# A change to a kernel

A Trainium2 kernel in raw Bass. Each change is traced through the code before it is run; then its result is given, and at the end why.

## The inputs

From the reference program:

~~~python
kernel_name = 'mk_macaron_d2_jaxref_r8_d09a91'
~~~

The reference program's inputs, by name, type and shape:

~~~text
L0_attn_x: float32 [2, 1024, 128]
L0_attn_W_Q: float32 [128, 128]
L0_attn_W_K: float32 [128, 128]
L0_attn_W_V: float32 [128, 128]
L0_attn_W_O: float32 [128, 128]
L0_ffn_Wg: float32 [128, 8]
L0_ffn_W_in: float32 [8, 128, 512]
L0_ffn_W_out: float32 [8, 256, 128]
L1_attn_ln1_g: float32 [128]
L1_attn_ln1_b: float32 [128]
L1_attn_in_W: float32 [128, 256]
L1_attn_in_b: float32 [256]
L1_attn_dw_W: float32 [128, 1, 3]
L1_attn_dw_b: float32 [128]
L1_attn_dt_W: float32 [128, 128]
L1_attn_dt_b: float32 [128]
L1_attn_b_W: float32 [128, 128]
L1_attn_b_b: float32 [128]
L1_attn_c_W: float32 [128, 128]
L1_attn_c_b: float32 [128]
L1_attn_a_log: float32 [128]
L1_attn_d_skip: float32 [128]
L1_attn_out_W: float32 [128, 128]
L1_attn_out_b: float32 [128]
L1_attn_ln2_g: float32 [128]
L1_attn_ln2_b: float32 [128]
L1_attn_f1_W: float32 [128, 256]
L1_attn_f1_b: float32 [256]
L1_attn_f2_W: float32 [256, 128]
L1_attn_f2_b: float32 [128]
L1_ffn_w_ln1: float32 [128]
L1_ffn_Wq: float32 [128, 1024]
L1_ffn_Wkva: float32 [128, 48]
L1_ffn_Wkvb: float32 [16, 512]
L1_ffn_Wo: float32 [1024, 128]
L1_ffn_w_ln2: float32 [128]
L1_ffn_Wgate: float32 [128, 8]
L1_ffn_expert_bias: float32 [8]
L1_ffn_Wg: float32 [8, 128, 64]
L1_ffn_Wu: float32 [8, 128, 64]
L1_ffn_Wd: float32 [8, 64, 128]
L1_ffn_sWg: float32 [1, 128, 64]
L1_ffn_sWu: float32 [1, 128, 64]
L1_ffn_sWd: float32 [1, 64, 128]
~~~

## The kernel

This version passes the check below. Parts that the changes do not touch are left out, as marked.

~~~python
import functools
from contextlib import ExitStack
import numpy as np
import concourse.bass as bass
from concourse import mybir
F32 = mybir.dt.float32
F16 = mybir.dt.float16
BF16 = mybir.dt.bfloat16
ALU = mybir.AluOpType
ACT = mybir.ActivationFunctionType
AX = mybir.AxisListType
P = 128
B, S, D = 2, 1024, 128
T = B * S
TT = 512
NT = T // TT
NTT = T // P
H = 16
QUAD = 4
NQ = H // QUAD
NN = B * NQ
KT = S // P
HD0 = D // H
E = 8
F0 = 256
CAP = -(-2 * T * 5 // (E * 4))
ROPE, NOPE, LAT = 32, 32, 16
I1 = 64
EPS = 1e-5
BIG = 1e30
CROW = 48
SLOPE_PIECES = 3
def diagonal_steps(base, both):
    return ([((p, base, 0, 512),) for p in range(2)]
            + [((p, base + 1, 0, 384), (p, base + 3, 384, 128)) for p in range(2)]
            + [((0, base + 2, 0, 256), (1, base + 2, 256, 256))])
SCORES = tuple(tuple([((p, kt, 0, 512),) for kt in range(4 * ph) for p in range(2)] + diagonal_steps(4 * ph, ph))
               for ph in range(2))
def unit_steps(ph):
    q = 4 * ph
    return tuple([tuple((p, q + i, q + i, 1, i * P, 0) for i in range(4)) for p in range(2)]
                 + [((p, q + 1, q, 1, 0, 1), (p, q + 3, q, 3, P, 1)) for p in range(2)]
                 + [tuple((p, q + 2, q, 2, 256 * p, 1) for p in range(2))]
                 + [((p, i, 0, 4, 0, 2),) for i in range(4, 4 * ph + 4) if ph for p in range(2)])
UNITS = (unit_steps(0), unit_steps(1))
def group_of_step(ph, i):
    return min(i // 2, len(SCORES[ph]) // 2)
NGRP = tuple(len(x) // 2 + 1 for x in SCORES)
def group_pieces(ph, g):
    return [(kt, off if g < NGRP[ph] - 1 else 0, w) for p, kt, off, w in SCORES[ph][2 * g] if p == 0]
def masked(ph, g):
    return g >= NGRP[ph] - 3
NG = sum(NGRP)
NPR = 4
def group(n, ph, g):
    return n * NG + ph * NGRP[0] + g
class Plan:
    COST = {"turn": 0.2, "sel": 0.95, "proj": 0.95, "ev": 0.6, "ln": 0.6, "rx": 0.6, "m4": 0.25, "ct": 0.25,
# ... lines 59 to 62 left out
    LAND = {"crow": 2.2, "send": 2.5, "put": 3.0, "kput": 2.5}
    def __init__(self, latent):
        self.latent = latent
        self.needs, self.streams, self.frees = {}, {}, {}
        self.build()
        self.simulate()
    def add(self, eng, stream, task, *needs):
        self.needs[task] = [x for x in needs if x is not None]
        self.streams.setdefault((eng, stream), []).append(task)
        return task
# ... lines 73 to 115 left out
    def prologue_plain(self):
        add = self.add
        for b in range(B):
            for w in range(2):
                q = add("PE", "pre", ("qk", b, w))
                h = add("ACT", "pre", ("qkh", b, w), q)
                self.frees[q] = [h, add("DVE", "pre", ("qkl", b, w), h)]
            v = add("PE", "pre", ("val", b))
            self.frees[v] = [add("ACT", "pre", ("vc", b), v)]
            add("SP", "put", ("send", b), ("qkl", b, 1))
            for m in range(b * NQ, b * NQ + NQ):
                add("SP", "put", ("put", m), ("send", b), ("put", m - 2) if m >= 2 else None)
# ... lines 128 to 167 left out
    def group_before(g):
        if g < 0:
            return None
        n, g = divmod(g, NG)
        return (n, 0, g) if g < NGRP[0] else (n, 1, g - NGRP[0])
    @staticmethod
    def phase_before(n, ph, kind):
        return (kind, n, 0) if ph else (kind, n - 1, 1) if n else None
# ... lines 176 to 200 left out
    MODE = {"sc": 1, "un": 1, "pv": 2}
# ... lines 202 to 307 left out
def plan_of(latent):
    return Plan(latent)
def build_program(nc, a, out):
    with ExitStack() as ctx:
        def sb(name, shape, dt=F32):
            return ctx.enter_context(nc.sbuf_tensor(name, shape, dt))
        def sem(name):
            return ctx.enter_context(nc.semaphore(name))
        XT = sb("XT", [P, T])
        XN = sb("XN", [P, T])
        YA = sb("YA", [P, T])
        QS = sb("QS", [P, H, S], F16)
        KS = sb("KS", [P, H, S], F16)
        PR = sb("PR", [P, NPR, QUAD, TT])
        VS = sb("VS", [P, 2, KT, QUAD, 32])
        OS = sb("OS", [P, S])
        ON = sb("ON", [P, S])
        RX = sb("RX", [P, S])
        HL = sb("HL", [P, 4, T], F16)
        WM = sb("WM", [P, 6144])
# ... lines 328 to 331 left out
        HLw = HL[:, :, :].rearrange("p a t -> p (a t)").bitcast(F32)
        w_in = WM[:, 0:4096].rearrange("p (e f) -> p e f", e=E)
        w_out = WM[:, 4096:6144].rearrange("p (e c o) -> p e c o", e=E, c=2)
        at = [0]
        def wm(n):
            at[0] += n
            assert at[0] <= 6144
            return WM[:, at[0] - n:at[0]]
# ... lines 340 to 343 left out
        w_gate1 = wm(9 * I1)
        w_up1 = wm(9 * I1)
        w_down1 = wm(5 * P).rearrange("p (g o) -> p g o", g=5)
# ... lines 347 to 368 left out
        epsc = sb("epsc", [P, 5])
        BM = sb("BM", [P, 2, 2, 2, 4, 3])
        M4 = sb("M4", [P, 2, 16])
        CT = sb("CT", [16, 2, P], F16)
# ... lines 373 to 375 left out
        def pr_part(o, n):
            return PRf[:, o:o + n]
        NSQ = pr_part(0, 2048).rearrange("p (a t) -> p a t", a=NT)
        NRS = pr_part(2048, 4096).rearrange("p (a b t) -> p a b t", a=NT, b=2)
        GB = pr_part(0, 8192).rearrange("p (a e t) -> p a e t", a=2, e=E)
        GE0 = HLw[:, 0:1536].rearrange("p (a t) -> p a t", a=3)
        HF = HLw[:, 1536:2560].rearrange("p (a t) -> p a t", a=2)
        HH = HLw[:, 2560:3328].bitcast(F16).rearrange("p (a t) -> p a t", a=3)
        HQ = HLw[:, 3328:4096].bitcast(F16).rearrange("p (a t) -> p a t", a=3)
        XH, XL = (YA[:, :].bitcast(F16)[:, i * T:(i + 1) * T] for i in range(2))
        QSh = QS[:, :, :].rearrange("p h s -> p (h s)")
        WIH, WIL = (QSh[:, i * 4096:(i + 1) * 4096].rearrange("p (e f) -> p e f", e=E) for i in range(2))
        WOH, WOL = (QSh[:, 8192 + i * 2048:10240 + i * 2048].rearrange("p (e c o) -> p e c o", e=E, c=2)
                    for i in range(2))
        WGUH, WGUL = (QSh[:, i * 1152:(i + 1) * 1152].rearrange("p (w f) -> p w f", w=2) for i in range(2))
        WDH, WDL = (QSh[:, 2304 + i * 640:2944 + i * 640].rearrange("p (g o) -> p g o", g=5) for i in range(2))
        V0 = YA[:, :].rearrange("p (i c) -> p i c", i=NTT)
        KSh = KS[:, :, :].rearrange("p h s -> p (h s)")
        XQH, XQL = (KSh[:, i:i + T] for i in (4 * S, 4 * S + T))
        WQH, WQL = (KSh[:, 12 * S + i * 1536:12 * S + (i + 1) * 1536].rearrange("p (w m) -> p w m", w=3)
                    for i in range(2))
        BT = sb("BT", [P, 4, TT])
        XP = QSf[:, 0:2 * (S + 2)].rearrange("p (b s) -> p b s", b=B)
        MX = QSf[:, 2560:2560 + T]
        SG = QSf[:, 5120:5120 + T]
# ... lines 401 to 403 left out
        DEC = KSf[:, 3 * T:4 * T]
        ST_ = pr_part(5120, T)
        TMP = BT[:, :, :]
# ... lines 407 to 412 left out
        ps = [ctx.enter_context(nc.psum_tensor(f"ps{i}", [P, 2, TT], F32)) for i in range(4)]
        def bank(i):
            return ps[i // 2][:, i % 2, :]
        OUT, MISC = ps[3][:, 0, :], ps[3][:, 1, :]
        gate_d = nc.dram_tensor("gates", (4, E, T), F32, kind="Internal").ap()
        qk_d = nc.dram_tensor("qk", (B, 2, H, 24, S), F16, kind="Internal").ap()
        q_d = nc.dram_tensor("q", (2, 2, QUAD, 64, S), F16, kind="Internal").ap()
# ... lines 420 to 435 left out
        s_wh, s_wlo = sem("s_wh"), sem("s_wlo")
        s_gg = sem("s_gg")
        s_hf = sem("s_hf")
        s_hh = sem("s_hh")
        s_gb = [sem(f"s_gb{g}") for g in range(4)]
        s_ag, s_ge, s_hid, s_out = sem("s_ag"), sem("s_ge"), sem("s_hid"), sem("s_out")
        s_hg = sem("s_hg")
        s_zero = sem("s_zero")
        s_cdma = sem("s_cdma")
# ... lines 445 to 492 left out
        class Chain:
            def __init__(self, eng, s):
                self.eng, self.s, self.n = eng, s, 0
            def up(self, ins):
                ins.then_inc(self.s, 1)
                self.n = self.n + 1
            def wait(self):
                self.eng.wait_ge(self.s, self.n)
            def link(self, ins):
                self.up(ins)
                self.wait()
# ... lines 504 to 506 left out
        def tsl(t, n=TT):
            return bass.ds(t * n, n)
# ... lines 509 to 527 left out
        N_WFIRST = 16 * 13
        def load_moe_weights(sp):
            sp.dma_start(w_in, a["W_in"].rearrange("e p f -> p e f")).then_inc(s_wm, 16)
            sp.dma_start(w_out, a["W_out"].rearrange("e (c p) o -> p e c o", p=P)).then_inc(s_wm, 16)
        N_CONST = 15
        def pool_const(pool):
# ... lines 534 to 543 left out
            for w in range(2):
                rows = slice(64 * w, 64 * w + 64)
                pool.wait_ge(s_const, 3 * w + 1)
                pool.affine_select(out=idA[rows, :, :], in_=idA[rows, :, :], compare_op=ALU.not_equal, fill=1.0,
                                   base=0, pattern=[[64, 2], [-1, P]], channel_multiplier=1).then_inc(s_const, 1)
                pool.affine_select(out=maskA[rows, :, :], in_=maskA[rows, :, :], compare_op=ALU.is_ge, fill=-BIG,
                                   base=0, pattern=[[64, 2], [-1, P]], channel_multiplier=1).then_inc(s_const, 1)
                pool.affine_select(out=maskB[rows, :, :], in_=maskB[rows, :, :], compare_op=ALU.is_ge, fill=-BIG,
                                   base=0, pattern=[[-64, 2], [1, P]], channel_multiplier=-1).then_inc(s_const, 1)
            pool.wait_ge(s_const, 7)
            pool.affine_select(out=lessall[:, :], in_=lessall[:, :], compare_op=ALU.is_ge, fill=0.0, base=0,
# ... lines 555 to 569 left out
        def pe_load(pe):
            pe.wait_ge(s_const, N_CONST)
            pe.wait_ge(s_x0, 16)
            for i in range(NTT):
                ins = pe.transpose(bank(i // 4)[:, (i % 4) * P:(i % 4 + 1) * P],
                                   PRf[:, i * P:(i + 1) * P], identf[:, :])
                if i % 4 == 3:
                    ins.then_inc(s_ld, 1)
        def dve_load(dve):
            for t in range(NT):
                dve.wait_ge(s_ld, t + 1)
                dve.tensor_copy(XT[:, t * TT:(t + 1) * TT], bank(t)).then_inc(s_xup, 1)
        def norm_src(mode):
            return YA if mode in ("rms", "ln2") else XT
        def pe_norm(pe, k, mode, ready):
            src = norm_src(mode)
            pe.wait_ge(*ready)
            for t in range(NT):
                pe.matmul(bank(t), mean_w[:, :], src[:, tsl(t)], start=True, stop=True).then_inc(s_mean, 1)
            for t in range(NT):
                pe.wait_ge(s_sq, 4 * k + t + 1)
                pe.matmul(bank(4 + t), mean_w[:, :], NSQ[:, t, :], start=True, stop=True).then_inc(s_var, 1)
        def dve_norm(dve, k, mode, w=None, b=None, ch=None, prev=None):
            src = norm_src(mode)
            centred = YA if mode == "fused" else XN
            def center(t):
                dve.wait_ge(s_mean, 4 * k + t + 1)
                if mode == "rms":
                    dve.tensor_copy(XN[:, tsl(t)], src[:, tsl(t)]).then_inc(s_xc, 1)
                else:
                    dve.tensor_tensor(centred[:, tsl(t)], src[:, tsl(t)], bank(t), ALU.subtract).then_inc(s_xc, 1)
            def scale(t):
                dve.wait_ge(s_rs, 4 * k + t + 1)
                r = NRS[:, t, 1 if mode == "fused" else 0, :]
                if w is None:
                    dve.tensor_tensor(XN[:, tsl(t)], XN[:, tsl(t)], r, ALU.mult).then_inc(s_xn, 1)
                elif b is None:
                    dve.scalar_tensor_tensor(out=XN[:, tsl(t)], in0=centred[:, tsl(t)], scalar=w, in1=r,
                                             op0=ALU.mult, op1=ALU.mult).then_inc(s_xn, 1)
                else:
                    ch.link(dve.scalar_tensor_tensor(out=XN[:, tsl(t)], in0=centred[:, tsl(t)], scalar=w, in1=r,
                                                     op0=ALU.mult, op1=ALU.mult))
                    dve.tensor_scalar(XN[:, tsl(t)], XN[:, tsl(t)], b, None, ALU.add).then_inc(s_xn, 1)
# ... lines 613 to 615 left out
                scale(t)
        FUSED = (3, 5, 7)
        def act_norm(act, k, mode, ch):
            act.activation(epsc[:, 4:5], epsc[:, 0:1], ACT.Ln)
            sq = YA if mode == "fused" else XN
            for t in range(NT):
                act.wait_ge(s_xc, 4 * k + t + 1)
                act.activation(NSQ[:, t, :], sq[:, tsl(t)], ACT.Square).then_inc(s_sq, 1)
            w = 1 if mode == "fused" else 0
            for t in range(NT):
                act.wait_ge(s_var, 4 * k + t + 1)
                act.activation(NRS[:, t, w, :], bank(4 + t), ACT.Ln, bias=epsc[:, w:w + 1],
                               scale=1.0 + EPS if w else 1.0).then_inc(s_va, 1)
                if w:
                    ch.up(act.copy(NRS[:, t, 0, :], bank(4 + t)))
            for t in range(NT):
                act.wait_ge(s_va, 4 * k + t + 1)
                act.activation(NRS[:, t, w, :], NRS[:, t, w, :], ACT.Exp, scale=-0.5).then_inc(s_rs, 1)
        def act_first_factor(act, ch):
            ch.wait()
            for t in range(NT):
                ch.up(act.activation(NRS[:, t, 0, :], NRS[:, t, 0, :], ACT.Ln, bias=epsc[:, 0:1]))
            ch.wait()
            for t in range(NT):
                act.activation(NRS[:, t, 0, :], NRS[:, t, 0, :], ACT.Exp, scale=-0.5).then_inc(s_r1, 1)
        def pool_first_norm(pool, k):
            pool.wait_ge(s_xn, 4 * (k + 1))
            for t in range(NT):
                pool.wait_ge(s_r1, NT * FUSED.index(k) + t + 1)
                pool.tensor_tensor(YA[:, tsl(t)], YA[:, tsl(t)], NRS[:, t, 0, :], ALU.mult).then_inc(s_y1, 1)
        def pe_router(pe, r, kn, w, cap):
            for i in range(NTT):
# ... lines 648 to 659 left out
        def act_router(act, r):
            act.wait_ge(s_rdv, 3 * r + 1)
            act.activation(rt[:, 1, 0:P], rt[:, 0, 0:P], ACT.Exp).then_inc(s_rac, 1)
        def dve_router(dve, r, cap, ch):
            def v3(i, o=0):
                return rt[:, i, o:o + P].rearrange("p (i e) -> p i e", e=E)
            def over_e(x):
                return x.unsqueeze(2).to_broadcast([P, NTT, E])
# ... lines 668 to 674 left out
            ch.link(dve.tensor_reduce(m[0], lg, AX.X, ALU.max))
            dve.tensor_tensor(v3(0), lg, over_e(m[0]), ALU.subtract).then_inc(s_rdv, 1)
            dve.wait_ge(s_rdv, 3 * r + 1)
            ch.link(dve.scalar_tensor_tensor(out=v3(3), in0=v3(0), scalar=0.0, in1=first,
# ... lines 679 to 690 left out
                def by_e(x):
                    return x.rearrange("p (b e) -> p e b", e=E)
                def eb(x):
                    return x.rearrange("p (e b) -> p e b", e=E)
# ... lines 695 to 739 left out
        def ag_base(r):
            return (0, NT * ST0, 2 * NT * ST0, 2 * NT * ST0 + NT * ST1)[r]
        def pairbank(u, g):
            return bank(2 + 2 * (u % 3) + g)
        W_UP, H_UP = 2.0 ** 8, 2.0 ** 4
        LAG = 3
        def moe_plan(r):
            steps = []
            if r < 2:
                for e in range(E):
                    for c in range(2):
                        fs = [slice(g * F0 + c * P, g * F0 + (c + 1) * P) for g in range(2)]
                        steps.append((P, e, e, [(WIH[:, e, f], WIL[:, e, f]) for f in fs],
                                      (WOH[:, e, c, :], WOL[:, e, c, :])))
                return steps
            for g in range(ST1):
                n = P if g < 4 else I1
                fs = slice(g * P, g * P + n)
                steps.append((n, g, g if g < 4 else None, [(WGUH[:, w, fs], WGUL[:, w, fs]) for w in range(2)],
                              (WDH[0:n, g, :], WDL[0:n, g, :])))
            return steps
        def moe_chunk(r, c):
            if r < 2:
                return [(w_in[:, c, :], WIH[:, c, :], WIL[:, c, :]),
                        (w_out[:, c, :, :], WOH[:, c, :, :], WOL[:, c, :, :])]
            n = P if c < 4 else I1
            fs = slice(c * P, c * P + n)
            return [(w_gate1[:, fs], WGUH[:, 0, fs], WGUL[:, 0, fs]), (w_up1[:, fs], WGUH[:, 1, fs], WGUL[:, 1, fs]),
                    (w_down1[0:n, c, :], WDH[0:n, c, :], WDL[0:n, c, :])]
        def moe_chunks(r):
            return E if r < 2 else ST1
        def chunk_base(r):
            return sum(moe_chunks(i) for i in range(r))
        def moe_schedule(r):
            plan = moe_plan(r)
            per = len(plan)
            each = per // moe_chunks(r)
            rows = []
            for u in range(NT * per):
                t, i = divmod(u, per)
                chunk = i // each + 2
                rows.append((u, t, plan[i], chunk if t == 0 and i % each == 0 and chunk < moe_chunks(r) else None,
                             t + 1 if i == per // 2 and t + 1 < NT else None))
            return rows
        def moe_parts(r):
            return (XH, XL) if r < 2 else (XQH, XQL)
        def pool_moe(pool, r):
            base, per = ag_base(r), len(moe_plan(r))
            for u, t, (n, _, gate, _, _), _, _ in moe_schedule(r):
                if gate is None:
                    pool.memset(epsc[:, 3:4], 0.0).then_inc(s_gg, 1)
                    continue
                pool.wait_ge(s_gb[gate // 2 if r < 2 else gate], 32 * (4 * r + t + 1))
                pool.wait_ge(s_ge, base + u + 1)
                pool.tensor_tensor(GE0[:, u % 3, :], GE0[:, u % 3, :], GB[:, t % 2, gate, :], ALU.mult).then_inc(s_gg, 1)
        def pe_moe(pe, r):
            base, plan = ag_base(r), moe_plan(r)
            per, (xh, xl) = len(plan), moe_parts(r)
            def three(dst, w, x, start, stop):
                pe.matmul(dst, w[0], x[0], start=start, stop=False)
                pe.matmul(dst, w[1], x[0], start=False, stop=False)
                return pe.matmul(dst, w[0], x[1], start=False, stop=stop)
            def out_mm(v):
                t, i = divmod(v, per)
                n, _, _, _, down = plan[i]
                pe.wait_ge(s_hid, base + v + 1)
                if i == 0 and t >= 2:
                    pe.wait_ge(s_xup, xup_base["moe", r] + t - 1)
                three(bank(t % 2), down, (HH[0:n, v % 3, :], HQ[0:n, v % 3, :]), i == 0,
                      i == per - 1).then_inc(s_out, 1)
            pe.wait_ge(s_rdv, 3 * (r + 1))
            pe.wait_ge(s_hg, r + 1)
            for u, t, (n, chunk, _, ws, _), _, _ in moe_schedule(r):
# ... lines 813 to 816 left out
                if u >= 3:
                    pe.wait_ge(s_hf, base + u - 2)
                for g in range(2):
                    ins = three(pairbank(u, g)[0:n, :], ws[g], (xh[:, tsl(t)], xl[:, tsl(t)]), True, True)
                ins.then_inc(s_ag, 1)
                if u >= LAG:
                    out_mm(u - LAG)
            for v in range(NT * per - LAG, NT * per):
                out_mm(v)
        def act_moe(act, r):
            base, plan = ag_base(r), moe_plan(r)
            per, (xh, _) = len(plan), moe_parts(r)
            def weights(c):
                for w, high_, _ in moe_chunk(r, c):
                    ins = act.activation(high_, w, ACT.Copy, scale=W_UP)
                ins.then_inc(s_wh, 1)
            def inputs(t):
                act.copy(xh[:, tsl(t)], XN[:, tsl(t)]).then_inc(s_xh, 1)
            def high(v):
                n = plan[v % per][0]
                act.wait_ge(s_hf, base + v + 1)
                if v >= 3:
                    act.wait_ge(s_out, base + v - 2)
                act.copy(HH[0:n, v % 3, :], HF[0:n, v % 2, :]).then_inc(s_hh, 1)
            act.wait_ge(s_wm if r < 2 else s_wl, 32 if r < 2 else N_WL)
            inputs(0)
            weights(0)
            weights(1)
            for u, t, (n, _, _, _, _), chunk, tile in moe_schedule(r):
                act.wait_ge(s_ag, base + u + 1)
                if u >= 3:
                    act.wait_ge(s_hf, base + u - 2)
                act.activation(GE0[0:n, u % 3, :], pairbank(u, 0)[0:n, :], ACT.Gelu if r < 2 else ACT.Silu,
                               scale=1.0 / W_UP).then_inc(s_ge, 1)
                if u:
                    high(u - 1)
                if chunk is not None:
                    weights(chunk)
                if tile is not None:
                    inputs(tile)
            high(NT * per - 1)
        def dve_moe(dve, r, ch):
            base, plan = ag_base(r), moe_plan(r)
            per, (xh, xl) = len(plan), moe_parts(r)
            def weights(c):
                dve.wait_ge(s_wh, chunk_base(r) + c + 1)
                for w, high_, low_ in moe_chunk(r, c):
                    ins = dve.scalar_tensor_tensor(out=low_, in0=w, scalar=W_UP, in1=high_,
                                                   op0=ALU.mult, op1=ALU.subtract)
                ins.then_inc(s_wlo, 1)
            def inputs(t):
                dve.wait_ge(s_xh, 4 * r + t + 1)
                dve.tensor_tensor(xl[:, tsl(t)], XN[:, tsl(t)], xh[:, tsl(t)], ALU.subtract).then_inc(s_xl, 1)
            def low(v):
                n = plan[v % per][0]
                dve.wait_ge(s_hh, base + v + 1)
                if v >= 3:
                    dve.wait_ge(s_out, base + v - 2)
                dve.tensor_tensor(HQ[0:n, v % 3, :], HF[0:n, v % 2, :], HH[0:n, v % 3, :],
                                  ALU.subtract).then_inc(s_hid, 1)
            def update(t):
                dve.wait_ge(s_out, base + (t + 1) * per)
                down = 1.0 / (W_UP * H_UP)
                if r < 2:
                    dve.scalar_tensor_tensor(out=XT[:, tsl(t)], in0=bank(t % 2), scalar=0.5 * down,
                                             in1=XT[:, tsl(t)], op0=ALU.mult, op1=ALU.add).then_inc(s_xup, 1)
                else:
                    ch.link(dve.scalar_tensor_tensor(out=YA[:, tsl(t)], in0=bank(t % 2), scalar=down,
                                                     in1=YA[:, tsl(t)], op0=ALU.mult, op1=ALU.add))
                    dve.scalar_tensor_tensor(out=XT[:, tsl(t)], in0=YA[:, tsl(t)], scalar=0.5, in1=XT[:, tsl(t)],
                                             op0=ALU.mult, op1=ALU.add).then_inc(s_xup, 1)
            dve.wait_ge(s_wm if r < 2 else s_wl, 32 if r < 2 else N_WL)
            inputs(0)
            weights(0)
            weights(1)
            for u, t, (n, _, _, _, _), chunk, tile in moe_schedule(r):
                dve.wait_ge(s_gg, base + u + 1)
                dve.wait_ge(s_ge, base + u + 1)
                if u >= 2:
                    dve.wait_ge(s_hid, base + u - 1)
                dve.scalar_tensor_tensor(out=HF[0:n, u % 2, :], in0=pairbank(u, 1)[0:n, :], scalar=H_UP / W_UP,
                                         in1=GE0[0:n, u % 3, :], op0=ALU.mult, op1=ALU.mult).then_inc(s_hf, 1)
                if u:
                    low(u - 1)
                if chunk is not None:
                    weights(chunk)
                if tile is not None:
                    inputs(tile)
                if u % per == LAG + 1 and t:
                    update(t - 1)
            low(NT * per - 1)
            update(NT - 1)
        def counter(k):
            pl = plan_of(k > 0)
            first, later = plan_of(False).total, plan_of(True).total
            def count(kind, *args):
                return (pl.count[(kind,) + args] + (first.get(kind, 0) if k else 0)
                        + later.get(kind, 0) * max(k - 1, 0))
            return count
        SC0 = float(np.float32(1.0) / np.sqrt(np.float32(HD0)))
        NORM_OF = (1, 3, 7)
        LASTS = [len(x) - 1 for x in SCORES]
        LASTU = [len(x) - 1 for x in UNITS]
        dest = (XT, YA, YA)
        def crow_value(k, n):
            return 64 * (NN * k + n + 1)
        def stk_value(k, m):
            return 64 * (m // 2 + 1) if k == 0 else 256 + 128 * (k - 1) + 32 * (m // 2 + 1)
        def bnc_value(k, m):
            return 96 if k == 0 else 96 + 256 * (k - 1) + 64 * (m // 2 + 1)
        def q_slots(k, n):
            return 2 * n if k == 0 else 4 * (n % 4)
        def hq(ph):
            return slice(ph * TT, (ph + 1) * TT)
        def two(x):
            return x.rearrange("p (h t) -> p h t", t=TT)
        K_A = (PRf[32:64, 6144:7168], OS[32:64, :])
        K_B = (PRf[32:64, 7168:8192], RX[32:64, :])
# ... lines 935 to 995 left out
        def pe_attn(pe, k, kn):
# ... lines 997 to 1002 left out
            for task in plan.order["PE"]:
# ... lines 1004 to 1012 left out
                elif kind == "un":
                    n, ph, i = args
                    if ph == 0 and i == 0:
# ... lines 1016 to 1018 left out
                        elif n == 0:
                            pe.wait_ge(s_zero, ZERO[0])
                            pe.wait_ge(s_cdma, 96)
                    pe_unit(pe, k, n, ph, i, pair).then_inc(s_un, 1)
# ... lines 1023 to 1089 left out
        def act_attn(act, k, ch):
# ... lines 1091 to 1096 left out
            for task in plan.order["ACT"]:
# ... lines 1098 to 1149 left out
                elif kind == "xqh":
                    t, = args
                    act.copy(XQH[:, tsl(t)], XN[:, tsl(t)]).then_inc(s_xqh, 1)
                elif kind == "kh":
                    b, = args
                    act.wait_ge(s_key, c("key", b))
                    act.copy(two(HL[0:32, b, S:2 * S]), ps[plan.pair[("key", b)]][0:32, :, :]).then_inc(s_kh, 1)
                elif kind == "lath":
                    m, = args
# ... lines 1159 to 1161 left out
                    act.activation(two(HL[:, 2, 0:S]), ps[plan.pair[("bld", m, 2)]][:, :, :], ACT.Copy,
                                   scale=1.0 / W_UP).then_inc(s_lath, 1)
                elif kind == "ffl":
                    t, = args
                    act.activation(NRS[:, t, 0, :], NRS[:, t, 0, :], ACT.Ln, bias=epsc[:, 0:1]).then_inc(s_ffl, 1)
                else:
                    t, = args
                    act.wait_ge(s_ffl, NT * (k - 1) + t + 1)
                    act.activation(NRS[:, t, 0, :], NRS[:, t, 0, :], ACT.Exp, scale=-0.5).then_inc(s_r1, 1)
        def dve_attn(dve, k, ch):
# ... lines 1172 to 1174 left out
            for task in plan.order["DVE"]:
# ... lines 1176 to 1213 left out
                elif kind == "qkl":
# ... lines 1215 to 1217 left out
                    dve.scalar_tensor_tensor(out=two(HL[:, 2 * w + 1, tok]), in0=ps[plan.pair[("qk", b, w)]][:, :, :],
                                             scalar=(SC0, 1.0)[w], in1=two(HL[:, 2 * w, tok]), op0=ALU.mult,
                                             op1=ALU.subtract).then_inc(s_qkl, 1)
                elif kind == "xql":
                    t, = args
                    dve.wait_ge(s_xqh, c("xqh", t))
                    dve.tensor_tensor(XQL[:, tsl(t)], XN[:, tsl(t)], XQH[:, tsl(t)], ALU.subtract).then_inc(s_xqlv, 1)
                elif kind == "wql":
                    dve.wait_ge(s_wqh, k)
# ... lines 1227 to 1238 left out
                elif kind == "kl":
                    b, = args
                    dve.wait_ge(s_kh, c("kh", b))
                    dve.tensor_tensor(two(HL[0:32, 2 + b, S:2 * S]), ps[plan.pair[("key", b)]][0:32, :, :],
                                      two(HL[0:32, b, S:2 * S]), ALU.subtract).then_inc(s_kl, 1)
                elif kind == "bt":
                    m, w = args
# ... lines 1246 to 1253 left out
                elif kind == "rot":
# ... lines 1255 to 1258 left out
                    dve.wait_ge(s_rotv, 3 * k - 1)
                    dve.tensor_tensor(two(HL[:, 1, 0:S]), b0, two(HL[:, 0, 0:S]), ALU.subtract).then_inc(s_rotv, 1)
                else:
                    m, = args
                    dve.wait_ge(s_lath, c("lath", m))
                    dve.scalar_tensor_tensor(out=two(HL[:, 3, 0:S]), in0=ps[plan.pair[("bld", m, 2)]][:, :, :],
                                             scalar=1.0 / W_UP, in1=two(HL[:, 2, 0:S]), op0=ALU.mult,
                                             op1=ALU.subtract).then_inc(s_latl, 1)
            dve.wait_ge(s_add, c("add", NN - 1, 1))
            s_done = s_xup if k == 0 else s_ya
            dve.memset(epsc[:, 2:3], 0.0).then_inc(s_done, 4)
        s_ya = sem("s_ya")
        def rot_value(k, m):
            return 3 * ((NN - 1) * (k - 1) + m)
        ZERO = (H + 6, H + 8)
        def pool_attn_setup(pool, k):
            if k:
                pool.wait_ge(s_xup, setup_after[k])
                pool.memset(V1[:, :, :, :].rearrange("p b a c -> p (b a c)"), 0.0).then_inc(s_zero, 1)
                pool.wait_ge(s_zero, ZERO[1] - 1)
                pool.memset(V1[:, :, :, LAT:LAT + 1].rearrange("p b a c -> p (b a) c"), 1.0).then_inc(s_zero, 1)
                return
            for h in range(H):
                pool.memset(KS[:, h, :].bitcast(F32), 0.0).then_inc(s_zero, 1)
            for h in range(12, H):
                pool.memset(QS[:, h, :].bitcast(F32), 0.0).then_inc(s_zero, 1)
            pool.memset(VS[:, :, :, :, :].rearrange("p n a j c -> p (n a j c)"), 0.0).then_inc(s_zero, 1)
            pool.wait_ge(s_zero, H + 5)
            pool.memset(VS[:, :, :, :, HD0:HD0 + 1].rearrange("p n a j c -> p (n a j) c"), 1.0).then_inc(s_zero, 1)
        def pool_attn(pool, k, ch):
            plan, c = plan_of(k > 0), counter(k)
            if k:
                pool.wait_ge(s_xn, 4 * (NORM_OF[k] + 1))
                fused = NT * FUSED.index(NORM_OF[k])
            else:
                pool.wait_ge(s_zero, ZERO[0])
            for place, task in enumerate(plan.order["POOL"]):
                kind, args = task[0], task[1:]
                before = plan.order["POOL"][place - 1] if place else ("start",)
                if before[0] == "krot":
                    pool.wait_ge(s_krot, 6 * (k - 1) + 3 * (before[1] + 1))
                if kind == "on":
                    n, ph = args
                    pool.wait_ge(s_rx, c("rx", n, ph))
                    if n:
                        pool.wait_ge(s_proj, c("proj", n - 1, ph))
                    pool.tensor_tensor(ON[:, hq(ph)], OS[:, hq(ph)], RX[:, hq(ph)], ALU.mult).then_inc(s_on, 1)
                elif kind == "vs":
                    n, = args
                    pool.wait_ge(s_vc, c("vc", n // NQ))
                    if n >= 2:
                        pool.wait_ge(s_pv, c("pv", n - 2, 1, NGRP[1] - 1))
                    src = V0[:, (n // NQ) * KT:(n // NQ + 1) * KT, (n % NQ) * 32:(n % NQ + 1) * 32]
                    pool.tensor_copy(VS[:, n % 2, :, :, 0:HD0],
                                     src.rearrange("p i (j d) -> p i j d", j=QUAD)).then_inc(s_vs, 1)
                elif kind == "xql":
                    t, = args
                    pool.wait_ge(s_xqh, c("xqh", t))
                    pool.tensor_tensor(XQL[:, tsl(t)], XN[:, tsl(t)], XQH[:, tsl(t)],
                                       ALU.subtract).then_inc(s_xqlp, 1)
                elif kind == "krot":
                    b, = args
                    done = 6 * (k - 1) + 3 * b
                    hi, lo = HL[32:64, b, S:2 * S], HL[32:64, 2 + b, S:2 * S]
                    pool.wait_ge(s_km, c("km", b))
                    if before[0] == "xql":
                        pool.wait_ge(s_xqlp, 2 * (k - 1) + before[1] - 1)
                    elif before[0] == "ffm":
                        pool.wait_ge(s_y1, fused + before[1] + 1)
                    elif before[0] == "rot":
                        pool.wait_ge(s_rot, rot_value(k, before[1]))
                    pool.tensor_tensor(hi, K_A[b], K_B[b], ALU.add).then_inc(s_krot, 1)
                    pool.tensor_tensor(K_A[b], K_A[b], K_B[b], ALU.add).then_inc(s_krot, 1)
                    pool.wait_ge(s_krot, done + 2)
                    pool.tensor_tensor(lo, K_A[b], hi, ALU.subtract).then_inc(s_krot, 1)
                elif kind == "rot":
                    m, = args
                    pool.wait_ge(s_bt, c("bt", m, 1))
                    pool.wait_ge(s_bnc[(m - 1) % 2], bnc_value(k, m - 1))
                    b0, b1 = BT[:, 0:2, :], BT[:, 2:4, :]
                    hi, lo = two(HL[:, 0, 0:S]), two(HL[:, 1, 0:S])
                    pool.tensor_tensor(hi, b0, b1, ALU.add).then_inc(s_rot, 1)
                    pool.tensor_tensor(b0, b0, b1, ALU.add).then_inc(s_rot, 1)
                    pool.wait_ge(s_rot, rot_value(k, m) - 1)
                    pool.tensor_tensor(lo, b0, hi, ALU.subtract).then_inc(s_rot, 1)
                else:
                    t, = args
                    pool.wait_ge(s_r1, fused + t + 1)
                    pool.tensor_tensor(YA[:, tsl(t)], YA[:, tsl(t)], NRS[:, t, 0, :], ALU.mult).then_inc(s_y1, 1)
        def sp_attn_consts(sp):
            sp.wait_ge(s_zero, H + 4)
            for w in range(2):
                sp.dma_start(KS[64 * w + 24:64 * w + 24 + SLOPE_PIECES, :, :], a["kpos"]).then_inc(s_cdma, 16)
                sp.dma_start(KS[64 * w + CROW:64 * w + CROW + 1, :, :], a["neg1"]).then_inc(s_cdma, 16)
        def sp_attn(sp, k):
            plan, c = plan_of(k > 0), counter(k)
            if k == 0:
                sp.wait_ge(s_out, ag_base(1))
                for w in range(2):
                    sp.dma_start(QS[64 * w + 24:64 * w + 24 + SLOPE_PIECES, :, :], a["slopes"][w]).then_inc(s_cdma, 16)
# ... lines 1359 to 1417 left out
        def sp_last_weights(sp):
            sp.wait_ge(s_xup, xup_base["moe", 1] + 4)
            loads = [(cosT, a["cosT"]), (sinT, a["sinT"]), (w_rope, a["w_rope"].rearrange("p (g m) -> p g m", g=NQ)),
                     (w_swap, a["w_swap"].rearrange("p (g m) -> p g m", g=NQ)), (w_kva, a["w_kva"]),
                     (w_gate1, a["w_gate1"]), (w_up1, a["w_up1"]), (w_down1[:, 0:4, :], a["Wd"].rearrange("(g e) i o -> (e i) g o", e=2)),
                     (w_down1[0:I1, 4, :], a["sWd"]), (w_rt1, a["Wgate"])]
            for dst, src in loads:
                sp.dma_start(dst, src).then_inc(s_wl, 16)
        N_WL = 16 * 10
        def pe_comp(pe):
            pe.wait_ge(s_wc, 64)
            for h in range(H):
                ins = pe.matmul(bank(6)[:, h * 32:(h + 1) * 32], wqn[:, h, :], wkb[:, h, :], start=True, stop=True)
            ins.then_inc(s_comp, 1)
            for h in range(H):
                g, j = divmod(h, QUAD)
                ins = pe.matmul(bank(7)[32 * j:32 * j + 32, g * P:(g + 1) * P], wkb[:, h, :], won[h // 8][:, h % 8, :],
                                start=True, stop=True)
            ins.then_inc(s_comp, 1)
        def act_comp(act):
            act.wait_ge(s_comp, 1)
            act.copy(w_lat[:, :, :].rearrange("p g m -> p (g m)"), bank(6)).then_inc(s_compd, 1)
            act.wait_ge(s_comp, 2)
            act.copy(wo1[:, :, :].rearrange("p g m -> p (g m)"), bank(7)).then_inc(s_compd, 1)
        A_ABS, A_LN, A_DEC, A_FFN = 2 * NT, 3 * NT, 4 * NT, 5 * NT
        s_sg = sem("s_sg")
        def dbc_bank(t, w):
            return bank(2 + 3 * (t % 2) + w)
# ... lines 1446 to 1468 left out
        def act_scan(act, ch):
# ... lines 1470 to 1486 left out
                act.wait_ge(s_sa, A_ABS + t + 1)
                ch.up(act.activation(DEC[:, tsl(t)], DEC[:, tsl(t)], ACT.Exp, scale=-1.0))
            ch.wait()
            for t in range(NT):
                act.activation(DEC[:, tsl(t)], DEC[:, tsl(t)], ACT.Ln, bias=1.0).then_inc(s_sa, 1)
            for t in range(NT):
                act.wait_ge(s_so, NT + t + 1)
                act.activation(DEC[:, tsl(t)], DTm[:, tsl(t)], ACT.Exp, scale=colw[:, 3:4]).then_inc(s_sa, 1)
        def pool_scan(pool):
            pool_first_norm(pool, 5)
            for t in range(NT):
                if t % 2 == 0:
                    pool.wait_ge(s_sd, 1 + t // 2)
                pool.wait_ge(s_sa, A_ABS + t + 1)
                pool.tensor_tensor(BTm[:, tsl(t)], BTm[:, tsl(t)], MX[:, tsl(t)], ALU.mult)
                pool.tensor_tensor(CTm[:, tsl(t)], CTm[:, tsl(t)], SG[:, tsl(t)], ALU.mult).then_inc(s_sg, 1)
                pool.tensor_tensor(SG[:, tsl(t)], MX[:, tsl(t)], SG[:, tsl(t)], ALU.mult).then_inc(s_sg, 1)
        def dve_scan(dve, kn, ch):
            def col(c):
                return colp[:, c:c + 1]
# ... lines 1507 to 1538 left out
            for t in range(NT):
                dve.wait_ge(s_sp, 2 * NT + t + 1)
                dve.scalar_tensor_tensor(out=YA[:, tsl(t)], in0=bank(5 + t % 2), scalar=col(C_OB),
                                         in1=YA[:, tsl(t)], op0=ALU.add, op1=ALU.add).then_inc(s_ya, 1)
        def pe_ffn(pe, kn):
            def down(t):
                pe.wait_ge(s_sa, A_FFN + 2 * (t + 1))
                if t >= 2:
                    pe.wait_ge(s_xup, xup_base["scan", 0] + t - 1)
                for c in range(2):
                    ins = pe.matmul(bank(2 + t % 2), w_f2[:, c, :], F1[:, t % 2, c, :], start=(c == 0), stop=(c == 1))
                ins.then_inc(s_sp, 1)
# ... lines 1551 to 1560 left out
        def out_count(t):
            return 3 * NT + (2 * t + 3 if t < NT - 1 else 2 * NT)
        def act_ffn(act):
            for t in range(NT):
                act.wait_ge(s_sp, 3 * NT + 1 if t == 0 else 3 * NT + 2 * t)
                if t >= 2:
                    act.wait_ge(s_sp, out_count(t - 2))
                for c in range(2):
                    act.activation(F1[:, t % 2, c, :], bank(4 * (t % 2) + c), ACT.Gelu,
                                   bias=colp[:, C_F1B0 + c:C_F1B0 + c + 1]).then_inc(s_sa, 1)
        def dve_ffn(dve, ch):
            for t in range(NT):
                dve.wait_ge(s_sp, out_count(t))
                ch.link(dve.scalar_tensor_tensor(out=YA[:, tsl(t)], in0=bank(2 + t % 2),
                                                 scalar=colp[:, C_F2B:C_F2B + 1], in1=YA[:, tsl(t)],
                                                 op0=ALU.add, op1=ALU.add))
                dve.tensor_tensor(XT[:, tsl(t)], XT[:, tsl(t)], YA[:, tsl(t)], ALU.add).then_inc(s_xup, 1)
        def pe_store(pe):
            pe.wait_ge(s_xup, xup_base["end", 0])
            for i in range(NTT):
                ins = pe.transpose(bank(i // 4)[:, (i % 4) * P:(i % 4 + 1) * P], XT[:, i * P:(i + 1) * P], identf[:, :])
                if i % 4 == 3:
                    ins.then_inc(s_ld, 1)
        def dve_store(dve):
            for t in range(NT):
                dve.wait_ge(s_ld, NT + t + 1)
                dve.tensor_copy(XN[:, tsl(t)], bank(t)).then_inc(s_fin, 1)
        def sp_store(sp):
            for t in range(NT):
                sp.wait_ge(s_fin, t + 1)
                sp.dma_start(out.rearrange("(i p) d -> p i d", p=P)[:, 4 * t:4 * t + 4, :],
                             XN[:, tsl(t)].rearrange("p (i d) -> p i d", i=4)).then_inc(s_store, 16)
            sp.wait_ge(s_store, 16 * NT)
# ... lines 1594 to 1712 left out
def shape_constants():
# ... lines 1714 to 1720 left out
    slope_rows = np.stack([np.repeat(np.tile(p.reshape(H // 2, 2).T, (1, 2))[:, :, None], S, 2) for p in pieces], 1)
# ... lines 1722 to 1729 left out
    return {"slopes": slope_rows, "kpos": kpos, "neg1": neg1, "cosT": np.tile(c32, (4, 1)), "sinT": np.tile(s32, (4, 1))}
# ... lines 1731 to 1766 left out
def kernel(**inputs):
    import concourse.bacc as bacc
    from concourse.bass_utils import run_bass_kernel_spmd
    arrays = layouts(inputs)
    nc = bacc.Bacc("TRN2", target_bir_lowering=False, num_devices=1)
    aps = {k: nc.dram_tensor(k, v.shape, mybir.dt.from_np(v.dtype), kind="ExternalInput").ap()
           for k, v in arrays.items()}
    out = nc.dram_tensor("out", (T, D), F32, kind="ExternalOutput").ap()
    build_program(nc, aps, out)
    r = run_bass_kernel_spmd(nc, [arrays], core_ids=[0])
    return r.results[0]["out"].reshape(B, S, D)
~~~

## The check

Each version is built for the chip and then run in the instruction-level simulator with its race detector on. The run must end, and the outputs must be finite and agree with the reference within bounds. A version can fail by a data race, a semaphore race, a deadlock, NaN or inf, wrong values, a read of memory that it has not written, or a refusal by the build. The simulator fills memory that was never written with NaN and refuses most reads of bytes that still belong to an earlier tile.

## Change 1, to the kernel above

~~~diff
--- before.py
+++ after.py
@@ -30,6 +30,7 @@
 BIG = 1e30
 CROW = 48
 SLOPE_PIECES = 3
+NHF = 5
 def diagonal_steps(base, both):
     return ([((p, base, 0, 512),) for p in range(2)]
             + [((p, base + 1, 0, 384), (p, base + 3, 384, 128)) for p in range(2)]
@@ -379,16 +380,11 @@
         NRS = pr_part(2048, 4096).rearrange("p (a b t) -> p a b t", a=NT, b=2)
         GB = pr_part(0, 8192).rearrange("p (a e t) -> p a e t", a=2, e=E)
         GE0 = HLw[:, 0:1536].rearrange("p (a t) -> p a t", a=3)
-        HF = HLw[:, 1536:2560].rearrange("p (a t) -> p a t", a=2)
-        HH = HLw[:, 2560:3328].bitcast(F16).rearrange("p (a t) -> p a t", a=3)
-        HQ = HLw[:, 3328:4096].bitcast(F16).rearrange("p (a t) -> p a t", a=3)
+        HF = HLw[:, 1536:4096].rearrange("p (a t) -> p a t", a=NHF)
         XH, XL = (YA[:, :].bitcast(F16)[:, i * T:(i + 1) * T] for i in range(2))
         QSh = QS[:, :, :].rearrange("p h s -> p (h s)")
         WIH, WIL = (QSh[:, i * 4096:(i + 1) * 4096].rearrange("p (e f) -> p e f", e=E) for i in range(2))
-        WOH, WOL = (QSh[:, 8192 + i * 2048:10240 + i * 2048].rearrange("p (e c o) -> p e c o", e=E, c=2)
-                    for i in range(2))
         WGUH, WGUL = (QSh[:, i * 1152:(i + 1) * 1152].rearrange("p (w f) -> p w f", w=2) for i in range(2))
-        WDH, WDL = (QSh[:, 2304 + i * 640:2944 + i * 640].rearrange("p (g o) -> p g o", g=5) for i in range(2))
         V0 = YA[:, :].rearrange("p (i c) -> p i c", i=NTT)
         KSh = KS[:, :, :].rearrange("p h s -> p (h s)")
         XQH, XQL = (KSh[:, i:i + T] for i in (4 * S, 4 * S + T))
@@ -436,9 +432,8 @@
         s_wh, s_wlo = sem("s_wh"), sem("s_wlo")
         s_gg = sem("s_gg")
         s_hf = sem("s_hf")
-        s_hh = sem("s_hh")
         s_gb = [sem(f"s_gb{g}") for g in range(4)]
-        s_ag, s_ge, s_hid, s_out = sem("s_ag"), sem("s_ge"), sem("s_hid"), sem("s_out")
+        s_ag, s_ge, s_out = sem("s_ag"), sem("s_ge"), sem("s_out")
         s_hg = sem("s_hg")
         s_zero = sem("s_zero")
         s_cdma = sem("s_cdma")
@@ -616,7 +611,7 @@
                 scale(t)
         FUSED = (3, 5, 7)
         def act_norm(act, k, mode, ch):
-            act.activation(epsc[:, 4:5], epsc[:, 0:1], ACT.Ln)
+            act.preload_act_table_set("natural_log_exp_and_others")
             sq = YA if mode == "fused" else XN
             for t in range(NT):
                 act.wait_ge(s_xc, 4 * k + t + 1)
@@ -741,7 +736,7 @@
             return (0, NT * ST0, 2 * NT * ST0, 2 * NT * ST0 + NT * ST1)[r]
         def pairbank(u, g):
             return bank(2 + 2 * (u % 3) + g)
-        W_UP, H_UP = 2.0 ** 8, 2.0 ** 4
+        W_UP = 2.0 ** 8
         LAG = 3
         def moe_plan(r):
             steps = []
@@ -750,22 +745,20 @@
                     for c in range(2):
                         fs = [slice(g * F0 + c * P, g * F0 + (c + 1) * P) for g in range(2)]
                         steps.append((P, e, e, [(WIH[:, e, f], WIL[:, e, f]) for f in fs],
-                                      (WOH[:, e, c, :], WOL[:, e, c, :])))
+                                      w_out[:, e, c, :]))
                 return steps
             for g in range(ST1):
                 n = P if g < 4 else I1
                 fs = slice(g * P, g * P + n)
                 steps.append((n, g, g if g < 4 else None, [(WGUH[:, w, fs], WGUL[:, w, fs]) for w in range(2)],
-                              (WDH[0:n, g, :], WDL[0:n, g, :])))
+                              w_down1[0:n, g, :]))
             return steps
         def moe_chunk(r, c):
             if r < 2:
-                return [(w_in[:, c, :], WIH[:, c, :], WIL[:, c, :]),
-                        (w_out[:, c, :, :], WOH[:, c, :, :], WOL[:, c, :, :])]
+                return [(w_in[:, c, :], WIH[:, c, :], WIL[:, c, :])]
             n = P if c < 4 else I1
             fs = slice(c * P, c * P + n)
-            return [(w_gate1[:, fs], WGUH[:, 0, fs], WGUL[:, 0, fs]), (w_up1[:, fs], WGUH[:, 1, fs], WGUL[:, 1, fs]),
-                    (w_down1[0:n, c, :], WDH[0:n, c, :], WDL[0:n, c, :])]
+            return [(w_gate1[:, fs], WGUH[:, 0, fs], WGUL[:, 0, fs]), (w_up1[:, fs], WGUH[:, 1, fs], WGUL[:, 1, fs])]
         def moe_chunks(r):
             return E if r < 2 else ST1
         def chunk_base(r):
@@ -802,11 +795,10 @@
             def out_mm(v):
                 t, i = divmod(v, per)
                 n, _, _, _, down = plan[i]
-                pe.wait_ge(s_hid, base + v + 1)
+                pe.wait_ge(s_hf, base + v + 1)
                 if i == 0 and t >= 2:
                     pe.wait_ge(s_xup, xup_base["moe", r] + t - 1)
-                three(bank(t % 2), down, (HH[0:n, v % 3, :], HQ[0:n, v % 3, :]), i == 0,
-                      i == per - 1).then_inc(s_out, 1)
+                pe.matmul(bank(t % 2), down, HF[0:n, v % NHF, :], start=(i == 0), stop=(i == per - 1)).then_inc(s_out, 1)
             pe.wait_ge(s_rdv, 3 * (r + 1))
             pe.wait_ge(s_hg, r + 1)
             for u, t, (n, chunk, _, ws, _), _, _ in moe_schedule(r):
@@ -832,12 +824,6 @@
                 ins.then_inc(s_wh, 1)
             def inputs(t):
                 act.copy(xh[:, tsl(t)], XN[:, tsl(t)]).then_inc(s_xh, 1)
-            def high(v):
-                n = plan[v % per][0]
-                act.wait_ge(s_hf, base + v + 1)
-                if v >= 3:
-                    act.wait_ge(s_out, base + v - 2)
-                act.copy(HH[0:n, v % 3, :], HF[0:n, v % 2, :]).then_inc(s_hh, 1)
             act.wait_ge(s_wm if r < 2 else s_wl, 32 if r < 2 else N_WL)
             inputs(0)
             weights(0)
@@ -848,13 +834,10 @@
                     act.wait_ge(s_hf, base + u - 2)
                 act.activation(GE0[0:n, u % 3, :], pairbank(u, 0)[0:n, :], ACT.Gelu if r < 2 else ACT.Silu,
                                scale=1.0 / W_UP).then_inc(s_ge, 1)
-                if u:
-                    high(u - 1)
                 if chunk is not None:
                     weights(chunk)
                 if tile is not None:
                     inputs(tile)
-            high(NT * per - 1)
         def dve_moe(dve, r, ch):
             base, plan = ag_base(r), moe_plan(r)
             per, (xh, xl) = len(plan), moe_parts(r)
@@ -867,21 +850,13 @@
             def inputs(t):
                 dve.wait_ge(s_xh, 4 * r + t + 1)
                 dve.tensor_tensor(xl[:, tsl(t)], XN[:, tsl(t)], xh[:, tsl(t)], ALU.subtract).then_inc(s_xl, 1)
-            def low(v):
-                n = plan[v % per][0]
-                dve.wait_ge(s_hh, base + v + 1)
-                if v >= 3:
-                    dve.wait_ge(s_out, base + v - 2)
-                dve.tensor_tensor(HQ[0:n, v % 3, :], HF[0:n, v % 2, :], HH[0:n, v % 3, :],
-                                  ALU.subtract).then_inc(s_hid, 1)
             def update(t):
                 dve.wait_ge(s_out, base + (t + 1) * per)
-                down = 1.0 / (W_UP * H_UP)
                 if r < 2:
-                    dve.scalar_tensor_tensor(out=XT[:, tsl(t)], in0=bank(t % 2), scalar=0.5 * down,
+                    dve.scalar_tensor_tensor(out=XT[:, tsl(t)], in0=bank(t % 2), scalar=0.5,
                                              in1=XT[:, tsl(t)], op0=ALU.mult, op1=ALU.add).then_inc(s_xup, 1)
                 else:
-                    ch.link(dve.scalar_tensor_tensor(out=YA[:, tsl(t)], in0=bank(t % 2), scalar=down,
+                    ch.link(dve.scalar_tensor_tensor(out=YA[:, tsl(t)], in0=bank(t % 2), scalar=1.0,
                                                      in1=YA[:, tsl(t)], op0=ALU.mult, op1=ALU.add))
                     dve.scalar_tensor_tensor(out=XT[:, tsl(t)], in0=YA[:, tsl(t)], scalar=0.5, in1=XT[:, tsl(t)],
                                              op0=ALU.mult, op1=ALU.add).then_inc(s_xup, 1)
@@ -892,19 +867,16 @@
             for u, t, (n, _, _, _, _), chunk, tile in moe_schedule(r):
                 dve.wait_ge(s_gg, base + u + 1)
                 dve.wait_ge(s_ge, base + u + 1)
-                if u >= 2:
-                    dve.wait_ge(s_hid, base + u - 1)
-                dve.scalar_tensor_tensor(out=HF[0:n, u % 2, :], in0=pairbank(u, 1)[0:n, :], scalar=H_UP / W_UP,
+                if u >= NHF:
+                    dve.wait_ge(s_out, base + u - NHF + 1)
+                dve.scalar_tensor_tensor(out=HF[0:n, u % NHF, :], in0=pairbank(u, 1)[0:n, :], scalar=1.0 / W_UP,
                                          in1=GE0[0:n, u % 3, :], op0=ALU.mult, op1=ALU.mult).then_inc(s_hf, 1)
-                if u:
-                    low(u - 1)
                 if chunk is not None:
                     weights(chunk)
                 if tile is not None:
                     inputs(tile)
                 if u % per == LAG + 1 and t:
                     update(t - 1)
-            low(NT * per - 1)
             update(NT - 1)
         def counter(k):
             pl = plan_of(k > 0)
~~~

### Trace

1. The hunks in order.
- `NHF = 5` is added.
- `HF` grows from 2 slots (HLw 1536:2560) to 5 slots (1536:4096). `HH`, `HQ`, `WOH`, `WOL`, `WDH` and `WDL` go.
- Semaphores `s_hh` and `s_hid` go.
- `act_norm`: the dummy Ln into `epsc[:, 4:5]` becomes `act.preload_act_table_set(...)`.
- `H_UP` goes. The down operand becomes fp32 `w_out[:, e, c, :]` or `w_down1[0:n, g, :]`.
- `moe_chunk` drops its down entries.
- `out_mm` waits `s_hf` and issues one fp32 matmul.
- `high` (ACT) and `low` (DVE) go. `update` scales by 0.5 or 1.0.
- The HF write waits `s_out` from `u >= NHF` and scales by `1.0 / W_UP`.

2. Layout of HF. 5 × 512 = 2560 words, and 4096 − 1536 = 2560, so the view is exact. `HLw` has 4·2048 fp16 = 4096 words, so HF ends at its end. GE0 occupies 0:1536 and does not overlap. The former HH and HQ ranges lie inside HF, so the footprint in HL is unchanged.

3. Legality of the new matmul. The stationary `w_out[:, e, c, :]` is [128, 128] fp32 and the moving `HF[0:n, v % NHF, :]` is [n, 512] fp32. The output is one bank of 512 fp32, the limit the Trainium skill gives. In round 2 with g = 4, n = 64 and both operands have 64 partitions from 0. Both dtypes are F32, as with `mean_w` against `src`. Rows 64 to 127 of that HF slot are not read.

4. Does PE see the down weights loaded? PE now reads WM directly, and the printed PE code has no `s_wm` wait. DVE runs `dve.wait_ge(s_wm if r < 2 else s_wl, 32 if r < 2 else N_WL)` before any HF write, and `out_mm` does `pe.wait_ge(s_hf, base + v + 1)`. Both waits are for the full load count (two loads of 16, ten loads of 16), so the chain DMA → DVE → `s_hf` → PE orders the first read. `w_down1[0:I1, 4, :]` is among the ten loads, and only 64 rows of it are used.

5. Can WM be overwritten before PE reads it? Earlier the converted copies protected the down weights; now WM lives until the last `out_mm`. The overwriting load printed is `sp_last_weights`, which waits `s_xup` for `xup_base["moe", 1] + 4`. The fourth update follows `dve.wait_ge(s_out, base + (t + 1) * per)` with t = 3, hence all 64 outputs of round 1. Between rounds 0 and 1, `w_in` already had to survive: round 1 converts it again under the same `s_wm` count of 32, which covers the loads of both `w_in` and `w_out`. No later load into `w_down1` is printed; the builder lines between are left out, and nothing shown contradicts the lifetime.

6. HF slot reuse. `if u >= NHF: dve.wait_ge(s_out, base + u - NHF + 1)`. At u = 5 the wait is base + 1, which means output 0 has finished reading slot 0. At u = 20 it is base + 16, output 15, slot 0. At u = 63 it is base + 59, output 58, slot 3, and 63 % 5 = 3. The count matches on every trip. The first five units of a round have no `s_out` wait; from round 1 on, the previous round's `update(NT - 1)` on the same DVE waited for all its outputs, so that round's output matmuls no longer read those slots.

7. Could the new wait form a cycle? PE at step u issues the gate/up matmuls after `s_hf >= base + u - 2`, then `out_mm(u - 3)`. DVE at u = 5 needs output 0, issued at PE step 3, which needs HF 0. DVE at u needs output u − 5, issued at PE step u − 2, which needs HF u − 5 for both its waits. At u = 63 output 58 is issued at step 61. No wait looks forward.

8. Updates. With per = 16, t = 1, DVE at u = 20 waits output 15, issued at PE step 18, which needs HF 15. With per = 5, t = 1, DVE at u = 9 waits output 4, issued at PE step 7. For t = 2 `out_mm(10)` at PE step 13 waits the first update, done by DVE at u = 9. PE reaches that point needing only HF up to 10, and DVE has issued HF 9 before the update. At the tail, outputs 17, 18 and 19 need HF 17 to 19; DVE at 19 writes HF before `update(2)`, which waits output 14. Then `update(3)` waits all 20. No cycle.

9. Waits lost with `high` and `low`. ACT formerly waited for `s_hf` of every unit, including the last three. GE0 is still covered inside a round: ACT at u waits `s_hf >= base + u - 2`, meaning HF u − 3, the previous user of slot u % 3, is finished. That HF waited `s_gg`, so Pool's multiply is finished too.

10. Can ACT run ahead after its last unit? The next ACT write that could touch GB is `NSQ` in `act_norm`, which shares PRf. It waits `s_xc` for norm k, signalled by DVE centring, which DVE issues after its last HF and updates. Those passed `s_gg` for the last unit, so Pool's reads of GB are over. GE0 of a later round is reached only past the same norm and router waits. This closes the early-ACT suspicion.

11. Pair banks. PE rewrites pairbank(u − 3) after HF u − 3; that HF waited `s_ge` u − 3, so ACT's Gelu read and DVE's read are both over. ACT reads bank 2 + 2(u % 3) while DVE reads the next bank, different banks. Banks 0 and 1 belong to outputs; `start=(i == 0)` clears the bits, the following matmuls add, and the reuse wait on `s_xup` for t ≥ 2 is kept. No collision arises.

12. Chunk counters. `weights` still increments `s_wh` and `s_wlo` once per chunk, on the last instruction; `moe_chunk` returns one or two entries, never an empty list. `chunk_base` is unchanged. The waits in the left-out lines of pe_moe cannot be checked, but the per-chunk totals they could use are the same. A use of `s_hid` or `s_hh` in a left-out line cannot be seen; every printed use is removed.

13. Scale. Up matmuls give W_UP × up, and `scalar=1.0 / W_UP` removes it; the gate is removed by the activation scale. The unscaled fp32 down weights then need no correction: 0.5 for rounds 0 and 1, 1.0 then 0.5 for round 2. The old factors H_UP and W_UP cancel likewise. Precision rises from a split of fp16 products to fp32.

14. The table preload. The Trainium skill names `natural_log_exp_and_others` as a set holding Ln and Exp, with cheap functions as filler in every set, and says a compiler pass puts a load before any activation that needs one. `epsc[:, 4:5]` has no other printed reader. The real Ln reads of `epsc` come after `s_var`, a chain from PE, which waited `s_const`. Whether the builder accepts the method cannot be shown here; the name is specific.

15. Weighing. No fault was found. The riskiest new access is PE reading WM as fp32 weights late in each round; the `s_wm`/`s_wl` wait before `s_hf` covers its start, and `sp.wait_ge(s_xup, xup_base["moe", 1] + 4)` its end. What remains is the preload call and the left-out lines. The forecast is a pass.

Verdict before the run: it passes the check (chance of passing: 84 in 100).

### Result

The version read memory that it had not written, or went out of bounds.

~~~text
RuntimeError: Attempt to read data for sbuf tensor QS (id: 9) accessed memory that's partially uninitialized
~~~

## Why change 1 failed

Another version passed the same check. Against the failing version (the hunks that bear on the fault; 4 others are left out):

~~~diff
--- before.py
+++ after.py
@@ -1242,7 +1245,7 @@
         s_ya = sem("s_ya")
         def rot_value(k, m):
             return 3 * ((NN - 1) * (k - 1) + m)
-        ZERO = (H + 6, H + 8)
+        ZERO = (H + 10, H + 12)
         def pool_attn_setup(pool, k):
             if k:
                 pool.wait_ge(s_xup, setup_after[k])
@@ -1252,10 +1255,10 @@
                 return
             for h in range(H):
                 pool.memset(KS[:, h, :].bitcast(F32), 0.0).then_inc(s_zero, 1)
-            for h in range(12, H):
+            for h in range(8, H):
                 pool.memset(QS[:, h, :].bitcast(F32), 0.0).then_inc(s_zero, 1)
             pool.memset(VS[:, :, :, :, :].rearrange("p n a j c -> p (n a j c)"), 0.0).then_inc(s_zero, 1)
-            pool.wait_ge(s_zero, H + 5)
+            pool.wait_ge(s_zero, H + 9)
             pool.memset(VS[:, :, :, :, HD0:HD0 + 1].rearrange("p n a j c -> p (n a j) c"), 1.0).then_inc(s_zero, 1)
         def pool_attn(pool, k, ch):
             plan, c = plan_of(k > 0), counter(k)
@@ -1318,7 +1321,7 @@
                     pool.wait_ge(s_r1, fused + t + 1)
                     pool.tensor_tensor(YA[:, tsl(t)], YA[:, tsl(t)], NRS[:, t, 0, :], ALU.mult).then_inc(s_y1, 1)
         def sp_attn_consts(sp):
-            sp.wait_ge(s_zero, H + 4)
+            sp.wait_ge(s_zero, H + 8)
             for w in range(2):
                 sp.dma_start(KS[64 * w + 24:64 * w + 24 + SLOPE_PIECES, :, :], a["kpos"]).then_inc(s_cdma, 16)
                 sp.dma_start(KS[64 * w + CROW:64 * w + CROW + 1, :, :], a["neg1"]).then_inc(s_cdma, 16)
~~~

`QSh` flattens QS into 16 heads of 1024 fp16. `WIH, WIL` cover 0:8192, heads 0 to 7. The removed `WOH, WOL` began at 8192 and 10240, each 2048 long, so they covered 8192:12288, heads 8 to 11. In the kernel before the change, `weights` wrote those heads in full on all 128 partitions, and `pool_attn_setup` cleared only the rest: `for h in range(12, H)`.

After the change nothing printed fills heads 8 to 11. The slope DMA writes three rows per 64-row half (24 to 26); the loads in lines left out write rows 0 to 23 and row 48, so rows 27 to 47 stay unwritten. A later read of QS, likely by a matmul of the first attention, meets unwritten rows: "partially uninitialized". The message names the tensor, not the instruction. The rule comes from the check: a version can fail by a read of memory that it has not written.

The repair clears `range(8, H)`. Four more increments move the counts: 16 + 8 = H + 8 for SP, H + 9 after VS, H + 10 and H + 12 in `ZERO`. That cures it.

On a chip those rows would hold whatever was left there. KS is zeroed, so finite leftovers likely multiply to zero, while NaN or inf patterns would not. Not run.

The trace in hindsight. Step 1 listed the removal of `WOH` and `WDH`, and no later step visited QS. Step 2 asked only about the HL side: "the footprint in HL is unchanged". The removed views were treated as dead names once their matmul readers were gone; that they also initialised storage for a later user was never asked.

The printed code showed it: the views lie at `8192 + i * 2048` in `QSh`, QS has 1024 elements per head, and `pool_attn_setup` starts its clearing at `range(12, H)`, exactly where `WOL` ended (12288 / 1024 = 12). That odd start is the sign that heads 0 to 11 relied on the MoE weights.

Step 15's "No fault was found" therefore rested on an incomplete list. The counts in steps 6 to 8 recount correctly, and the failing version was built and ran as far as its read of QS, so the builder accepts the preload method doubted in step 14.

To carry over. When a change removes views that alias a larger buffer, work out the byte range whose writes vanish and check that each later reader of that buffer still finds every byte written, especially where a memset clears only part of it.
